# A change to a kernel

A Trainium2 kernel in raw Bass. Each change is traced through the code before it is run; then its result is given, and at the end why.

## The inputs

From the reference program:

~~~python
kernel_name = 'mk_flamingo_gated_d1_seqx_r4_f6b77b'
~~~

The reference program's inputs, by name, type and shape:

~~~text
x: float32 [8, 256, 512]
ctx_2048: float32 [8, 256, 512]
mask_SxS2_bc0: bool [256, 256]
mask_BxS2_bk0: bool [8, 256]
g_xattn: float32 [1]
g_ffn: float32 [1]
L0_xattn_Wq: float32 [512, 512]
L0_xattn_bq: float32 [512]
L0_xattn_Wk: float32 [128, 512]
L0_xattn_bk: float32 [128]
L0_xattn_Wv: float32 [128, 512]
L0_xattn_bv: float32 [128]
L0_xattn_Wo: float32 [512, 512]
L0_xattn_bo: float32 [512]
L0_ffn_gate: float32 [8, 512]
L0_ffn_expert_bias: float32 [8]
L0_ffn_w1: float32 [8, 256, 512]
L0_ffn_w2: float32 [8, 512, 256]
L0_ffn_w3: float32 [8, 256, 512]
L0_ffn_shared_w1: float32 [256, 512]
L0_ffn_shared_w2: float32 [512, 256]
L0_ffn_shared_w3: float32 [256, 512]
~~~

## The kernel

This version passes the check below. Parts that the changes do not touch are left out, as marked.

~~~python
from contextlib import ExitStack
import concourse.bass as bass
from concourse import mybir
ALU = mybir.AluOpType
ACT = mybir.ActivationFunctionType
AX_X = mybir.AxisListType.X
F32 = mybir.dt.float32
# ... lines 8 to 13 stand in the diff
D = 512
NT = L // P
DC = D // P
H = 32
HD = D // H
G = 8
R = H // G
CH = 4
E = 8
HID = 256
HC = HID // P
TILES = B * NT
UNITS = 32
LAG = 12
EPS = 1e-5
# ... lines 29 to 38 stand in the diff
def hold(eng, met, *waits):
    waits = [(s, n) for s, n in waits if not (isinstance(n, int) and n <= 0)]
    if all(isinstance(n, int) for _, n in waits):
        for s, n in waits:
            eng.wait_ge(s, n)
        return
    for _, n in waits:
        if not isinstance(n, int):
            eng.compute_val(n)
    eng.wait_ge(*met)
    for s, n in waits:
        eng.wait_ge(s, n)
def attention_phase(nc, y_d, xb_d, sc_d, gates, ident_b, w13, x, ctxT, bc_mask, bc_maskT, pad_mask, g_xattn, g_ffn, WqT, bq, WkT, bk, WvT, bv, WoT, bo,
          gateT, expert_bias, w13T, s1T, s2T, s3T, ident_in):
    with ExitStack() as ctx:
        def sb(name, shape, dt=F32):
            return ctx.enter_context(nc.sbuf_tensor(name, shape, dt))
        def sem(name):
            return ctx.enter_context(nc.semaphore(name))
# ... lines 58 to 80 left out
        a_dn = sb("a_dn", [P, DC, L])
        a_hi = sb("a_hi", [P, DC, L], F32R)
        a_lo = sb("a_lo", [P, DC, L], F32R)
# ... lines 84 to 90 left out
        x_hi = sb("x_hi", [P, DC, L], F32R)
        x_lo = sb("x_lo", [P, DC, L], F32R)
        x_bf = sb("x_bf", [P, NT, DC, P], BF16)
        x2 = sb("x2", [P, NT, D])
        k_sg = sb("k_sg", [P, 2, L], F32R)
        q_sg = sb("q_sg", [P, 2, 2, L], F32R)
        s_g = sb("s_g", [P, HC, L])
        g_hi = sb("g_hi", [P, HC, L], F32R)
        g_lo = sb("g_lo", [P, HC, L], F32R)
# ... lines 100 to 105 stand in the diff
        bv_b = sb("bv_b", [P, P])
        tgbo = sb("tgbo", [P, D])
        bq_c = sb("bq_c", [P, CH])
        bk_c = sb("bk_c", [P, 1])
# ... lines 110 to 133 left out
        psa = [ctx.enter_context(nc.psum_tensor(f"psa_{i}", [P, 512], F32)) for i in range(2)]
        psm = [ctx.enter_context(nc.psum_tensor(f"psm_{i}", [P, 512], F32)) for i in range(2)]
        s_const = sem("s_const")
        s_wraw = [sem(f"s_wraw{i}") for i in range(3)]
        s_whi = sem("s_whi")
# ... lines 139 to 144 stand in the diff
        s_c = sem("s_c")
        s_csp = sem("s_csp")
        s_ln1 = sem("s_ln1")
# ... lines 148 to 150 left out
        s_free = sem("s_free")
# ... lines 152 to 160 left out
        s_p2 = sem("s_p2")
# ... lines 162 to 171 left out
        s_an = sem("s_an")
        s_ahi = sem("s_ahi")
        s_alo = sem("s_alo")
        s_xr = sem("s_xr")
        s_xrb = sem("s_xrb")
        s_ln2 = sem("s_ln2")
# ... lines 178 to 180 left out
        s_xhi = sem("s_xhi")
        s_xbw = sem("s_xbw")
        s_eg = sem("s_eg")
# ... lines 184 to 193 stand in the diff
        raws = [[WqT, WkT, WvT], [WoT, s1T, s3T], [s2T, gateT]]
        N_W = [3, 6, 8]
        pr = probs[:, :, :].rearrange("p s n -> p (s n)")
# ... lines 197 to 200 left out
        N_PREP, N_FIRST = len(PREP), len(items(True, True, False))
# ... lines 202 to 205 left out
        def passes(eng, body, prepare):
            prepare(0, {name: k for k, (_, name) in enumerate(PREP)}, 0)
            body(0, True, True, False, N_PREP, N_PREP % 2)
            with eng.Fori(1, B - 1) as i:
                body(i, True, True, True, i * N_FULL + (BASE1 - N_FULL), BASE1 % 2)
            b7 = BASE1 + N_FULL * (B - 2)
            body(B - 1, True, False, True, b7, b7 % 2)
            body(B, False, False, True, b7 + N_LAST, (b7 + N_LAST) % 2)
        def numbered(attn, nxt, prev, base):
            order = items(attn, nxt, prev)
            idx = {name: base + k for k, (_, name) in enumerate(order)}
            par = {name: k for k, (_, name) in enumerate(order)}
            at = {u: [name for v, name in order if v == u] for u in range(UNITS)}
            return idx, par, at
# ... lines 220 to 224 left out
        def _(sp):
            def f(ap):
                return ap.bitcast(F32)
            sp.dma_start(x_in[:, :, :], x[0].rearrange("t p d -> p t d")).then_inc(s_x, 16)
            sp.dma_start(c_raw[:, :, :], ctxT[0]).then_inc(s_c, 16)
            for src, (_, n, slot) in zip(raws[0], lots[0]):
                sp.dma_start(pr[:, slot * 512:slot * 512 + n], src).then_inc(s_wraw[0], 16)
            consts = [(ident[:, :], ident_in),
                      (bq_c[:, :], bq), (bk_c[:, :], bk),
                      (bv_b[:, :], bv.partition_broadcast(P)), (tgbo[:, :], bo.partition_broadcast(P)),
                      (eb_b[:, :], expert_bias.partition_broadcast(P)),
# ... lines 236 to 242 stand in the diff
            sp.dma_start(pad_d, f(pad_f[:, :])).then_inc(s_padw, 16)
            def load_weights(lot):
                sp.wait_ge(s_wlo, N_W[lot - 1])
                for src, (_, n, slot) in zip(raws[lot], lots[lot]):
# ... lines 247 to 253 stand in the diff
                ready((s_csp, nb * 2))
                sp.dma_start(c_raw[:, :, :], ctxT[nb]).then_inc(s_c, 16)
            def store_k(nb, idx):
                ready((s_free, idx["K"] + 1))
                sp.dma_start(k_d[nb], f(k_sg[:, :, :])).then_inc(s_kw, 16)
            def store_q(nb, c, idx):
                ready((s_free, idx[f"Q{c}"] + 1))
                sp.dma_start(q_d[nb, c], f(q_sg[:, c % 2])).then_inc(s_qw[c % 2], 16)
            def load_stack(nb, c):
                ready((s_p2, nb * UNITS - UNITS + 8 * c + 8), (s_qw[c % 2], nb * 32 + 16 * (c // 2) + 16),
                      (s_kw, nb * 16 + 16))
                qs, ks = stack(qst, c), stack(kst, c)
                qv = q_d[nb, c].rearrange("(s d) w q -> w d s q", d=HD)
                kv = k_d[nb, 32 * c:32 * c + 32].rearrange("(s d) w q -> w d s q", d=HD)
                for row, w in ((0, hi), (HD, lo), (2 * HD, hi)):
                    sp.dma_start(f(qs[row:row + HD]), qv[w]).then_inc(s_stk[c], 16)
                for row, w in ((0, hi), (HD, hi), (2 * HD, lo)):
                    sp.dma_start(f(ks[row:row + HD]), kv[w]).then_inc(s_stk[c], 16)
                sp.dma_start(f(ks[ROW_PAD:ROW_PAD + 1]), pad_d[bass.ds(nb, 1)].unsqueeze(1).broadcast_to([1, 2, L]))\
                  .then_inc(s_stk[c], 16)
            def max_row(b, c, idx):
                ready((s_free, idx[f"MT{c}"] + 1))
                sp.dma_start(f(stack(qst, c)[ROW_MAX:ROW_MAX + 1]), f(mrow[:, c % 2, :])).then_inc(s_max, 16)
# ... lines 277 to 280 left out
            def load_sums(b):
                for i in range(2):
                    ready((s_aw[i], b * 32 + 32))
                sp.dma_start(den[:, :], a_d[b, :, HD, :]).then_inc(s_den, 16)
                sp.dma_start(a_dn[:, :, :].rearrange("p c q -> p (c q)"), a_d[b, :, 0:HD, :]).then_inc(s_ar, 16)
            def store_r(b):
                ready((s_rd, b + 1))
                sp.dma_start(r_d[b], rden[:, :]).then_inc(s_rw, 16)
            def load_r(b):
                ready((s_rw, b * 16 + 16))
                sp.dma_start(f(a_lo[:, :, :].rearrange("p c q -> p (c q)")),
                             r_d[b].unsqueeze(1).broadcast_to([G, HD, CH * L])).then_inc(s_rr, 16)
            def load_residual(b):
                ready((s_yw, b * 32))
                sp.dma_start(x2[:, :, :], x[b].rearrange("t p d -> p t d")).then_inc(s_xr, 16)
# ... lines 296 to 299 left out
            def store_scores(b):
                ready((s_rt, b * ROUTE + ROUTE))
                sp.dma_start(sc_d[bass.ds(b * NT, NT)].rearrange("t p e -> p t e"), sc[:, :, :]).then_inc(s_scw, 16)
# ... lines 303 to 305 left out
            def prepare(nb, idx, par):
# ... lines 307 to 315 left out
            def body(b, attn, nxt, prev, base, par0):
                idx, _, at = numbered(attn, nxt, prev, base)
                if nxt:
                    load_next(b + 1)
                if prev:
                    load_residual(b - 1)
                for u in range(UNITS):
                    if u == 2 and prev:
                        max_row(b - 1, 3, idx)
                    if u == 4 and attn:
                        load_stack(b, 2)
                    if prev and u in (4, 10, 14):
                        store_a(b - 1, {4: 1, 10: 2, 14: 3}[u])
                    if attn and u == 28:
                        store_a(b, 0)
                    if u == 9 and nxt:
                        store_k(b + 1, idx)
                    if u == 10 and attn:
                        max_row(b, 0, idx)
                    if u == 11 and attn:
                        load_stack(b, 3)
                    if nxt and u in (12, 14, 16, 18):
                        store_q(b + 1, (u - 12) // 2, idx)
                    if u == 15 and prev:
                        load_sums(b - 1)
                    if u == 17 and prev:
                        store_r(b - 1)
                    if u == 17 and attn:
                        max_row(b, 1, idx)
                    if u == 19 and prev:
                        load_r(b - 1)
                    if nxt and u == 20:
                        load_stack(b + 1, 0)
                    if u == 25 and attn:
                        max_row(b, 2, idx)
                    if u == 27 and prev:
# ... lines 352 to 362 stand in the diff
                sp.wait_ge(s, n)
        @block.gpsimd
        def _(pool):
# ... lines 366 to 373 left out
            def ready(*waits):
                hold(pool, (s_prep, 4 + E), *waits)
            for e in range(E):
                pool.dma_start(w13[:, e], w13T[e]).then_inc(s_w13, 16)
            def split_context(nb):
                ready((s_c, nb * 16 + 16))
                pool.tensor_copy(c_hi[:, :, :], c_raw[:, :, :]).then_inc(s_csp, 1)
                pool.wait_ge(s_csp, nb * 2 + 1)
                pool.tensor_tensor(c_lo[:, :, :], c_raw[:, :, :], c_hi[:, :, :].bitcast(F32), ALU.subtract)\
                    .then_inc(s_csp, 1)
            def deviation1(nb):
                pool.wait_ge(s_ln1, nb * LN + 4)
# ... lines 386 to 388 left out
            def deviation2(b, t):
                pool.wait_ge(s_ln2, b * LN2 + 3 * t + 3)
                pool.tensor_tensor(rs2[:, t:t + 1], ve2[:, t:t + 1], mhalf[:, 0:1], ALU.pow).then_inc(s_rs2, 1)
            def values(b, c, idx):
                waits = [(s_pv, b * G - G + 2 * c + 2)]
                if idx is not None:
                    waits.append((s_free, idx["V"] + 1))
                ready(*waits)
# ... lines 397 to 399 left out
            def residual_bias(b):
                pool.wait_ge(s_xr, b * 16 + 16)
                if isinstance(b, int) and b == 0:
# ... lines 403 to 418 stand in the diff
                    residual_bias(b - 1)
                if nxt:
                    deviation1(b + 1)
                    split_context(b + 1)
# ... lines 423 to 440 stand in the diff
                values(nb, 0, idx)
                values(nb, 1, None)
            def body0(b, attn, nxt, prev, base, par0):
                if isinstance(b, int) and b == 0:
                    values(0, 2, None)
                    values(0, 3, None)
                body(b, attn, nxt, prev, base, par0)
            passes(pool, body0, prepare0)
# ... lines 449 to 455 stand in the diff
                for w, n, slot in lots[lot]:
                    act.activation(w[hi][:, :], pr[:, slot * 512:slot * 512 + n], ACT.Copy).then_inc(s_whi, 1)
            high_weights(0)
            def item(name, b, n, par, idx):
                m = psm[par]
                if name in ("T0", "T1"):
                    t = int(name[1])
                    act.wait_ge(s_item, n + 1)
                    act.activation(x_hi[:, :, t * P:t * P + P], m[:, :].rearrange("p (c q) -> p c q", c=DC), ACT.Copy)\
                        .then_inc(s_thi, 1)
                elif name == "K":
                    act.wait_ge(s_item, n + 1)
                    wait(act, s_kw, b * 16)
                    act.activation(k_sg[:, hi, :], m[:, 0:L], ACT.Identity, bias=bk_c[:, 0:1]).then_inc(s_khi, 1)
                elif name[0] == "Q":
                    c = int(name[1])
                    act.wait_ge(s_item, n + 1)
                    wait(act, s_qw[c % 2], b * 32 + 16 * (c // 2))
                    act.activation(q_sg[:, c % 2, hi, :], m[:, 0:L], ACT.Identity, bias=bq_c[:, c:c + 1])\
                        .then_inc(s_qhi, 1)
                elif name[0] == "X":
                    t = int(name[1])
                    act.wait_ge(s_item, n + 1)
                    wait(act, s_xbw, b * 16)
                    mv = m[:, :].rearrange("p (c q) -> p c q", c=DC)
                    act.activation(x_bf[:, t], mv, ACT.Copy).then_inc(s_xbf, 1)
                    act.activation(x_hi[:, :, t * P:t * P + P], mv, ACT.Copy).then_inc(s_xhi, 1)
                elif name == "G1":
                    act.wait_ge(s_free, n + 1)
                    act.activation(eg[:, :, :], lg[:, :, :], ACT.Exp, scale=-1.0).then_inc(s_eg, 1)
# ... lines 486 to 492 stand in the diff
                act.activation(probs[:, v % 8, :], ps2[v % 2][:, :, :].rearrange("p h q -> p (h q)"), ACT.Exp,
                               scale=HD ** -0.5).then_inc(s_exp, 1)
            def values_out(b, g):
                act.wait_ge(s_pv, b * G + g + 1)
                wait(act, s_aw[(g // 2) % 2], b * 32 + 16 * (g // 4))
                act.activation(a_sb[:, (g // 2) % 2, g % 2, :], psa[g % 2][:, 0:L], ACT.Copy).then_inc(s_aev, 1)
            def prepare(nb, idx, par):
                for _, name in PREP:
                    item(name, nb, idx[name], idx[name] % 2, idx)
# ... lines 502 to 504 left out
            def body(b, attn, nxt, prev, base, par0):
                idx, par, at = numbered(attn, nxt, prev, base)
                for u in range(UNITS):
                    for name in at[u]:
# ... lines 509 to 516 stand in the diff
                    w = v - 6
                    if w % 4 == 0 and (attn if w >= 0 else prev):
                        values_out(b if w >= 0 else b - 1, w % UNITS // 4)
# ... lines 520 to 529 stand in the diff
            def norm1(nb):
# ... lines 531 to 537 stand in the diff
                dve.wait_ge(s_ln1, nb * LN + 3)
                dve.tensor_scalar(ve1[:, :], mv1[:, :, 1], EPS, None, ALU.add).then_inc(s_ln1, 1)
                dve.wait_ge(s_rs1, nb + 1)
                for t in range(NT):
                    dve.tensor_scalar(x_n[:, t, :], x_in[:, t, :], mv1[:, t, 0:1], rs1[:, t:t + 1],
                                      ALU.subtract, ALU.mult).then_inc(s_xn1, 1)
# ... lines 544 to 550 stand in the diff
            def norm2(b, t):
                dve.wait_ge(s_rs2, b * NT + t + 1)
                dve.tensor_scalar(x_n[:, t, :], x2[:, t, :], mv2[:, t, 0:1], rs2[:, t:t + 1],
                                  ALU.subtract, ALU.mult).then_inc(s_xn2, 1)
            def route(b):
# ... lines 556 to 563 left out
                step(dve.tensor_scalar(eg[:, :, :], eg[:, :, :], 1.0, None, ALU.add))
                step(dve.reciprocal(sg[:, :, :], eg[:, :, :]))
                step(dve.tensor_tensor(sel[:, :, :], sg[:, :, :], eb_b[:, :].unsqueeze(1).broadcast_to([P, NT, E]),
                                       ALU.add))
# ... lines 568 to 582 left out
            def item(name, b, n, par):
                m = psm[par]
                k = int(name[-1]) if name[-1].isdigit() else 0
                if name[0] == "T":
                    dve.wait_ge(s_thi, b * NT + k + 1)
                    dve.tensor_tensor(x_lo[:, :, k * P:k * P + P], m[:, :].rearrange("p (c q) -> p c q", c=DC),
                                      x_hi[:, :, k * P:k * P + P].bitcast(F32), ALU.subtract).then_inc(s_free, 1)
                elif name == "K":
                    dve.wait_ge(s_khi, b + 1)
                    dve.scalar_tensor_tensor(k_sg[:, lo, :], m[:, 0:L], bk_c[:, 0:1], k_sg[:, hi, :].bitcast(F32),
                                             ALU.add, ALU.subtract).then_inc(s_free, 1)
                elif name[0] == "Q":
                    dve.wait_ge(s_qhi, b * CH + k + 1)
                    dve.scalar_tensor_tensor(q_sg[:, k % 2, lo, :], m[:, 0:L], bq_c[:, k:k + 1],
                                             q_sg[:, k % 2, hi, :].bitcast(F32),
                                             ALU.add, ALU.subtract).then_inc(s_free, 1)
                elif name == "V":
                    dve.wait_ge(s_item, n + 1)
                    wait(dve, s_vst, b * CH)
                    dve.tensor_tensor(v_tmp[:, :, :], m[:, 0:2 * P].rearrange("p (t n) -> p t n", t=NT),
                                      bv_b[:, :].unsqueeze(1).broadcast_to([P, NT, P]), ALU.add).then_inc(s_free, 1)
                elif name[:2] == "MT":
                    dve.wait_ge(s_item, n + 1)
                    wait(dve, s_max, b * 64 + 16 * (k - 1))
                    dve.tensor_scalar(mrow[:, k % 2, :], m[0:16, 0:P], -1.0, FLOOR, ALU.mult, ALU.min)\
                        .then_inc(s_free, 1)
                elif name[0] == "W":
                    dve.wait_ge(s_item, n + 1)
                    dve.wait_ge(s_xrb, b + 1)
                    dve.scalar_tensor_tensor(x2[:, k, :], m[:, :], gates[:, 0:1], x2[:, k, :],
                                             ALU.mult, ALU.add).then_inc(s_free, 1)
                elif name[0] == "X":
                    dve.wait_ge(s_xhi, b * NT + k + 1)
                    dve.tensor_tensor(x_lo[:, :, k * P:k * P + P], m[:, :].rearrange("p (c q) -> p c q", c=DC),
                                      x_hi[:, :, k * P:k * P + P].bitcast(F32), ALU.subtract).then_inc(s_free, 1)
                elif name[0] == "G":
                    dve.wait_ge(s_item, n + 1)
# ... lines 620 to 626 stand in the diff
                                             ALU.mult, ALU.add).then_inc(s_free, 1)
            def split_weights(lot):
                k = N_W[lot - 1] if lot else 0
                for w, n, slot in lots[lot]:
                    k += 1
                    dve.wait_ge(s_whi, k)
                    dve.tensor_tensor(w[lo][:, :], pr[:, slot * 512:slot * 512 + n], w[hi][:, :].bitcast(F32),
                                      ALU.subtract).then_inc(s_wlo, 1)
            def prepare(nb, idx, par):
                norm1(nb)
                split_weights(0)
                for _, name in PREP:
                    item(name, nb, idx[name], idx[name] % 2)
                split_weights(1)
                split_weights(2)
            def body(b, attn, nxt, prev, base, par0):
                idx, par, at = numbered(attn, nxt, prev, base)
                for u in range(UNITS):
                    if attn:
                        g, w = u // 4, u % 4
                        c = g // 2
                        dve.wait_ge(s_p1, b * UNITS + u + 1)
# ... lines 649 to 655 stand in the diff
                        dve.reciprocal(rden[:, :], den[:, :]).then_inc(s_rd, 1)
# ... lines 657 to 664 stand in the diff
                        if name[0] == "W":
                            norm2_stats(b - 1, int(name[1]), idx[name])
# ... lines 667 to 673 stand in the diff
        def _(pe):
            def split_mm(outp, a, w, start=True, stop=True, flip=False):
                n = len(a[0])
                k = 0
                for c in range(n):
                    for i, j in ((hi, hi), (hi, lo), (lo, hi)):
                        last = pe.matmul(outp, a[i][c], w[j][c], start=(k == 0), stop=(k == 3 * n - 1))
                        k += 1
                return last
# ... lines 683 to 686 left out
            def item(name, b, n, par, idx):
                m = psm[par]
                wait(pe, s_free, n - 1)
                k = int(name[-1]) if name[-1].isdigit() else 0
                if name[0] in "TX" :
                    if name[0] == "T":
                        pe.wait_ge(s_xn1, b * NT + k + 1)
                    else:
                        pe.wait_ge(s_xn2, b * NT + k + 1)
                    for c in range(DC):
                        last = pe.transpose(m[:, c * P:c * P + P], x_n[:, k, c * P:c * P + P], ident[:, :])
                elif name == "K":
                    pe.wait_ge(s_csp, b * 2 + 2)
                    last = split_mm(m[:, 0:L], cols(Wk, P, 0, P), toks(c_hi, c_lo, 0, L))
                elif name == "V":
                    for t in range(NT):
                        last = split_mm(m[:, t * P:t * P + P], toks(c_hi, c_lo, t * P, t * P + P), cols(Wv, P, 0, P))
                elif name[0] == "Q":
                    pe.wait_ge(s_free, idx["T1"] + 1)
                    last = split_mm(m[:, 0:L], cols(Wq, D, k * P, k * P + P), toks(x_hi, x_lo, 0, L))
                elif name[:2] == "MT":
# ... lines 708 to 714 stand in the diff
                elif name[0] == "G":
# ... lines 716 to 728 stand in the diff
                    pe.wait_ge(s_stk[c], (b * 7 + 7) * 16)
                wait(pe, s_mx, b * UNITS + u - 1)
                qs, ks = stack(qst, c), stack(kst, c)
# ... lines 732 to 743 stand in the diff
                    pe.wait_ge(s_max, (b * CH + c + 1) * 16)
                wait(pe, s_exp, b * UNITS + v - 1)
# ... lines 746 to 754 stand in the diff
                    pe.wait_ge(s_vst, b * CH + g // 2 + 1)
                wait(pe, s_aev, b * G + g - 1)
                o = psa[g % 2]
                for kc in range(NT):
                    for j in range(R):
                        slot = (4 * g + 2 * (j // 2) + kc) % 8
                        last = pe.matmul(o[32 * j:32 * j + 32, 0:L], v_st[:, kc, g, :],
                                         probs[:, slot, (j % 2) * L:(j % 2) * L + L], start=(kc == 0), stop=(kc == 1))
                last.then_inc(s_pv, 1)
            def prepare(nb, idx, par):
                pe.wait_ge(s_wlo, N_W[0])
# ... lines 766 to 786 stand in the diff
def expert_phase(nc, y_d, xb_d, sc_d, gates, ident_b, w13, w2T, out):
    LAG_T, LAG_D = 2, 3
    with ExitStack() as ctx:
        def sb(name, shape, dt=F32):
            return ctx.enter_context(nc.sbuf_tensor(name, shape, dt))
        def sem(name):
            return ctx.enter_context(nc.semaphore(name))
        w2 = sb("w2", [P, E, HC, D], BF16)
# ... lines 795 to 799 left out
        hidT = sb("hidT", [P, 2, HC, P], BF16)
        res = sb("res", [P, 2, D])
        ps_h = [ctx.enter_context(nc.psum_tensor(f"ps_h{i}", [P, 2, HID], F32)) for i in range(4)]
        ps_t = [ctx.enter_context(nc.psum_tensor(f"ps_t{i}", [P, HC, P], BF16)) for i in range(2)]
        ps_o = [ctx.enter_context(nc.psum_tensor(f"ps_o{i}", [P, D], F32)) for i in range(2)]
# ... lines 805 to 818 left out
        K = 2 * E
        block = ctx.enter_context(nc.Block())
        def passes(eng, body):
            body(0, True, False)
            with eng.Fori(1, TILES // 2) as i:
                body(i, True, True)
            body(TILES // 2, False, True)
        @block.sync
        def _(sp):
            def load(i, t):
                wait(sp, s_up, i * K + t * E - E)
                wait(sp, s_res, i * 2 + t - 1)
                sp.dma_start(xb[:, t], xb_d[i * 2 + t]).then_inc(s_tin[t], 16)
# ... lines 832 to 853 left out
        def _(pe):
            def products(i, k):
# ... lines 856 to 860 left out
                for c in range(DC):
                    last = pe.matmul(o, xb[:, t, c, :], w13[:, e, c, :], start=(c == 0), stop=(c == DC - 1))
                last.then_inc(s_up, 1)
            def turn(i, k):
                pe.wait_ge(s_hid, i * K + k + 1)
                wait(pe, s_hTc, i * K + k - 1)
                for c in range(HC):
                    last = pe.transpose(ps_t[k % 2][:, c, :], hid[:, k % 2, c * P:c * P + P], ident_b[:, :])
                last.then_inc(s_hT, 1)
            def down(i, k):
# ... lines 871 to 876 left out
                for c in range(HC):
                    last = pe.matmul(ps_o[t][:, :], hidT[:, k % 2, c, :], w2[:, e, c, :],
                                     start=(e == 0 and c == 0), stop=(e == E - 1 and c == HC - 1))
                last.then_inc(s_dn, 1)
            def body(i, this, last):
                for k in range(K):
                    if this:
                        products(i, k)
                    for lag, work in ((LAG_T, turn), (LAG_D, down)):
                        if this if k >= lag else last:
                            work(i if k >= lag else i - 1, (k - lag) % K)
            passes(pe, body)
        @block.scalar
        def _(act):
            def body(i, this, last):
                if not this:
                    return
                for k in range(K):
                    t, e = k // E, k % E
                    act.wait_ge(s_up, i * K + k + 1)
                    wait(act, s_hid, i * K + k - 1)
                    act.activation(up[:, k % 2, :], ps_h[k % 4][:, 0, :], ACT.Silu, scale=sc[:, t, e:e + 1])                       .then_inc(s_sl, 1)
            passes(act, body)
        @block.vector
        def _(dve):
# ... lines 902 to 916 left out
            def body(i, this, last):
                for k in range(K):
                    if this:
                        gated(i, k)
                    if this if k >= LAG_T else last:
                        turned(i if k >= LAG_T else i - 1, (k - LAG_T) % K)
                    j = k - LAG_D
                    if (j % K) % E == E - 1 and (this if j >= 0 else last):
                        result(i if j >= 0 else i - 1, j % K)
            passes(dve, body)
def build(nc, x, ctxT, bc_mask, bc_maskT, pad_mask, g_xattn, g_ffn, WqT, bq, WkT, bk, WvT, bv, WoT, bo,
# ... lines 928 to 931 left out
    with ExitStack() as ctx:
        gates = ctx.enter_context(nc.sbuf_tensor("gates", [P, 2], F32))
        ident_b = ctx.enter_context(nc.sbuf_tensor("ident_b", [P, P], BF16))
        w13 = ctx.enter_context(nc.sbuf_tensor("w13", [P, E, DC, 2 * HID], BF16))
# ... lines 936 to 976 left out
~~~

## The check

Each version is built for the chip and then run in the instruction-level simulator with its race detector on. The run must end, and the outputs must be finite and agree with the reference within bounds. A version can fail by a data race, a semaphore race, a deadlock, NaN or inf, wrong values, a read of memory that it has not written, or a refusal by the build. The simulator fills memory that was never written with NaN and refuses most reads of bytes that still belong to an earlier tile.

## Change 1, to the kernel above

~~~diff
--- before.py
+++ after.py
@@ -8,6 +8,7 @@
 F32R = mybir.dt.float32r
 BF16 = mybir.dt.bfloat16
 U8 = mybir.dt.uint8
+I32 = mybir.dt.int32
 P = 128
 B = 8
 L = 256
@@ -29,10 +30,10 @@
 MASKED = -1e30
 FLOOR = 1e25
 ROW_PAD, ROW_MAX, STACK = 48, 49, 50
-PREP = [(5, "T0"), (6, "T1"), (8, "K"), (12, "Q0"), (14, "Q1"), (16, "Q2"), (18, "Q3"), (19, "V")]
+PREP = [(7, "T0"), (8, "T1"), (10, "K"), (12, "Q0"), (14, "Q1"), (16, "Q2"), (18, "Q3"), (19, "V")]
 MAXT = [(9, "MT0"), (17, "MT1"), (25, "MT2")]
-TAIL = [(1, "MT3"), (22, "W0"), (23, "W1"), (26, "X0"), (27, "X1"), (28, "G0"), (28, "G1"),
-        (29, "H0"), (30, "H1"), (31, "D0"), (31, "D1")]
+TAIL = [(1, "MT3"), (23, "W0"), (24, "W1"), (26, "X0"), (27, "X1"), (28, "H0"), (29, "H1"),
+        (30, "G0"), (30, "G1"), (31, "D0"), (31, "D1")]
 def items(attn, nxt, prev):
     got = (MAXT if attn else []) + (PREP if nxt else []) + (TAIL if prev else [])
     return sorted(got, key=lambda x: x[0])
@@ -100,6 +101,13 @@
         mneg = sb("mneg", [P, NT, L], BF16)
         mnegT = sb("mnegT", [P, NT, L], BF16)
         m_u8 = x2[:, 0, :].bitcast(U8)[:, 0:2 * NT * L].rearrange("p (w t k) -> p w t k", w=2, t=NT)
+        row0 = x2[:, 0, :].bitcast(U8)[:, 2 * NT * L:2 * NT * L + L]
+        unlike = x_bf[:, :, :, :].rearrange("p t c q -> p (t c q)")[:, 0:NT * L].rearrange("p (t k) -> p t k", t=NT)
+        pad01 = x2[0:B, 1, 0:L]
+        ones_b = sb("ones_b", [P, B], BF16)
+        differs = sb("differs", [P, 1], BF16)
+        general = sb("general", [B, 1], I32)
+        same = sb("same", [B, 1])
         pad_u8 = sb("pad_u8", [B, L], U8)
         pad_f = sb("pad_f", [B, L], F32R)
         ident = sb("ident", [P, P])
@@ -139,6 +147,8 @@
         s_wlo = sem("s_wlo")
         s_prep = sem("s_prep")
         s_cprep = sem("s_cprep")
+        s_same = sem("s_same")
+        s_count = sem("s_count")
         s_gate = sem("s_gate")
         s_padw = sem("s_padw")
         s_x = sem("s_x")
@@ -184,10 +194,13 @@
         s_rt = sem("s_rt")
         s_scw = sem("s_scw")
         s_silu = sem("s_silu")
-        s_gsp = sem("s_gsp")
+        s_act = sem("s_act")
+        s_ghi = sem("s_ghi")
+        s_glo = sem("s_glo")
         s_yw = sem("s_yw")
         s_w13 = sem("s_w13")
         hi, lo = 0, 1
+        N_CONST = 12
         lots = [[(Wq, DC * D, 0), (Wk, DC * P, 4), (Wv, DC * P, 5)],
                 [(Wo, DC * D, 0), (S1, DC * HID, 4), (S3, DC * HID, 6)],
                 [(S2, HC * D, 0), (Gt, DC * E, 2)]]
@@ -236,7 +249,7 @@
                       (gates[:, 0:1], g_xattn.partition_broadcast(P)), (gates[:, 1:2], g_ffn.partition_broadcast(P)),
                       (m_u8[:, 0], bc_mask.rearrange("(t p) k -> p t k", p=P)),
                       (m_u8[:, 1], bc_maskT.rearrange("(t p) k -> p t k", p=P)),
-                      (pad_u8[:, :], pad_mask)]
+                      (row0, bc_mask[0].partition_broadcast(P)), (pad_u8[:, :], pad_mask)]
             for dst, src in consts:
                 sp.dma_start(dst, src).then_inc(s_const, 16)
             sp.wait_ge(s_cprep, 3)
@@ -247,7 +260,7 @@
                     sp.dma_start(pr[:, slot * 512:slot * 512 + n], src).then_inc(s_wraw[lot], 16)
             load_weights(1)
             def ready(*waits):
-                hold(sp, (s_const, 16 * 11), *waits)
+                hold(sp, (s_const, 16 * N_CONST), *waits)
             def load_next(nb):
                 ready((s_xn1, nb * NT))
                 sp.dma_start(x_in[:, :, :], x[nb].rearrange("t p d -> p t d")).then_inc(s_x, 16)
@@ -352,11 +365,10 @@
                         store_xb(b - 1, idx)
                     if nxt and u == 28:
                         load_stack(b + 1, 1)
-                    if u == 30 and prev:
-                        store_scores(b - 1)
                     if u == 31 and prev:
                         store_y(b - 1, 0, idx)
                         store_y(b - 1, 1, idx)
+                        store_scores(b - 1)
             passes(sp, body, prepare)
             for s, n in ((s_yw, 32 * B), (s_xbw, 16 * B), (s_scw, 16 * B), (s_kw, 16 * B), (s_rw, 16 * B),
                          (s_qw[0], 32 * B), (s_qw[1], 32 * B), (s_aw[0], 32 * B), (s_aw[1], 32 * B)):
@@ -403,16 +415,6 @@
                     pool.wait_ge(s_cprep, 4)
                 pool.tensor_tensor(x2[:, :, :], x2[:, :, :], tgbo[:, :].unsqueeze(1).broadcast_to([P, NT, D]), ALU.add)\
                     .then_inc(s_xrb, 1)
-            def low_values(b):
-                pool.wait_ge(s_ahi, b + 1)
-                pool.tensor_tensor(a_lo[:, :, :], a_dn[:, :, :], a_hi[:, :, :].bitcast(F32), ALU.subtract)\
-                    .then_inc(s_alo, 1)
-            def split_hidden(b, h, idx):
-                ready((s_free, idx[f"H{h}"] + 1))
-                pool.tensor_copy(g_hi[:, h, :], s_g[:, h, :]).then_inc(s_gsp, 1)
-                pool.wait_ge(s_gsp, b * 4 + 2 * h + 1)
-                pool.tensor_tensor(g_lo[:, h, :], s_g[:, h, :], g_hi[:, h, :].bitcast(F32), ALU.subtract)\
-                    .then_inc(s_gsp, 1)
             def body(b, attn, nxt, prev, base, par0):
                 idx, _, at = numbered(attn, nxt, prev, base)
                 if prev:
@@ -423,18 +425,13 @@
                 if prev and attn:
                     values(b, 2, None)
                     values(b, 3, None)
-                if prev:
-                    low_values(b - 1)
                 if nxt:
                     values(b + 1, 0, idx)
                 if prev:
                     deviation2(b - 1, 0)
                     deviation2(b - 1, 1)
-                    split_hidden(b - 1, 0, idx)
                 if nxt:
                     values(b + 1, 1, None)
-                if prev:
-                    split_hidden(b - 1, 1, idx)
             def prepare0(nb, idx, par):
                 deviation1(nb)
                 split_context(nb)
@@ -449,7 +446,7 @@
             pool.wait_ge(s_w13, 16 * E)
         @block.scalar
         def _(act):
-            act.wait_ge(s_const, 16 * 11)
+            act.wait_ge(s_const, 16 * N_CONST)
             act.activation(gates[:, :], gates[:, :], ACT.Tanh).then_inc(s_gate, 1)
             def high_weights(lot):
                 act.wait_ge(s_wraw[lot], 16 * len(lots[lot]))
@@ -486,7 +483,7 @@
                 elif name[0] == "H":
                     h = int(name[1])
                     act.wait_ge(s_item, n + 1)
-                    act.activation(s_g[:, h, :], m[:, 0:L], ACT.Silu).then_inc(s_silu, 1)
+                    act.activation(s_g[:, h, :], m[:, 0:L], ACT.Tanh, scale=0.5).then_inc(s_silu, 1)
             def exps(b, v):
                 act.wait_ge(s_p2, b * UNITS + v + 1)
                 wait(act, s_pv, b * G + (v - 8) // 4 + 1)
@@ -509,8 +506,14 @@
                         nb = b - 1 if (u, name) in TAIL else b + 1
                         item(name, nb, idx[name], (par0 + par[name]) % 2, idx)
                     if u == 21 and prev:
-                        act.wait_ge(s_an, b)
-                        act.activation(a_hi[:, :, :], a_dn[:, :, :], ACT.Copy).then_inc(s_ahi, 1)
+                        for t in range(NT):
+                            act.wait_ge(s_an, b * NT - NT + t + 1)
+                            act.activation(a_hi[:, :, t * P:t * P + P], a_dn[:, :, t * P:t * P + P], ACT.Copy)\
+                                .then_inc(s_ahi, 1)
+                    if u in (29, 30) and prev:
+                        h = u - 29
+                        act.wait_ge(s_free, idx[f"H{h}"] + 1)
+                        act.activation(g_hi[:, h, :], s_g[:, h, :], ACT.Copy).then_inc(s_ghi, 1)
                     v = u - LAG
                     if attn if v >= 0 else prev:
                         exps(b if v >= 0 else b - 1, v % UNITS)
@@ -520,10 +523,20 @@
             passes(act, body, prepare)
         @block.vector
         def _(dve):
-            dve.wait_ge(s_const, 16 * 11)
+            dve.wait_ge(s_const, 16 * N_CONST)
+            dve.memset(ones_b[:, :], 1.0).then_inc(s_same, 1)
+            dve.tensor_tensor(unlike, m_u8[:, 0], row0.unsqueeze(1).broadcast_to([P, NT, L]), ALU.not_equal).then_inc(s_same, 1)
+            dve.wait_ge(s_same, 2)
+            dve.tensor_reduce(differs[:, :], unlike, mybir.AxisListType.XY, ALU.max).then_inc(s_same, 1)
             dve.tensor_scalar(mneg[:, :, :], m_u8[:, 0], MASKED, None, ALU.mult).then_inc(s_cprep, 1)
             dve.tensor_scalar(mnegT[:, :, :], m_u8[:, 1], MASKED, None, ALU.mult).then_inc(s_cprep, 1)
-            dve.tensor_scalar(pad_f[:, :], pad_u8[:, :], MASKED, None, ALU.mult).then_inc(s_cprep, 1)
+            dve.wait_ge(s_count, 1)
+            dve.tensor_copy(general[:, :], psa[0][0:B, 0:1]).then_inc(s_same, 1)
+            dve.tensor_scalar(same[:, :], psa[0][0:B, 0:1], 0.0, None, ALU.is_equal).then_inc(s_same, 1)
+            dve.wait_ge(s_same, 5)
+            dve.scalar_tensor_tensor(pad01, row0[0:B], same[:, 0:1], pad_u8[:, :], ALU.mult, ALU.max).then_inc(s_same, 1)
+            dve.wait_ge(s_same, 6)
+            dve.tensor_scalar(pad_f[:, :], pad01, MASKED, None, ALU.mult).then_inc(s_cprep, 1)
             dve.wait_ge(s_gate, 1)
             dve.tensor_scalar(tgbo[:, :], tgbo[:, :], gates[:, 0:1], None, ALU.mult).then_inc(s_cprep, 1)
             dve.tensor_copy(ident_b[:, :], ident[:, :]).then_inc(s_cprep, 1)
@@ -531,7 +544,7 @@
                 dve.wait_ge(s_x, nb * 16 + 16)
                 for t in range(NT):
                     dve.bn_stats(st1[:, t, :], x_in[:, t, :]).then_inc(s_ln1, 1)
-                hold(dve, (s_const, 16 * 11), (s_ln1, nb * LN + 2))
+                hold(dve, (s_const, 16 * N_CONST), (s_ln1, nb * LN + 2))
                 for t in range(NT):
                     last = dve.bn_aggr(mv1[:, t, :], st1[:, t, :])
                 last.then_inc(s_ln1, 1)
@@ -544,7 +557,7 @@
             def norm2_stats(b, t, n):
                 dve.wait_ge(s_free, n + 1)
                 dve.bn_stats(st2[:, t, :], x2[:, t, :]).then_inc(s_ln2, 1)
-                hold(dve, (s_const, 16 * 11), (s_ln2, b * LN2 + 3 * t + 1))
+                hold(dve, (s_const, 16 * N_CONST), (s_ln2, b * LN2 + 3 * t + 1))
                 dve.bn_aggr(mv2[:, t, :], st2[:, t, :]).then_inc(s_ln2, 1)
                 dve.wait_ge(s_ln2, b * LN2 + 3 * t + 2)
                 dve.tensor_scalar(ve2[:, t:t + 1], mv2[:, t, 1:2], EPS, None, ALU.add).then_inc(s_ln2, 1)
@@ -620,7 +633,11 @@
                     dve.tensor_copy(lg[:, k, :], m[:, 0:E]).then_inc(s_free, 1)
                 elif name[0] == "H":
                     dve.wait_ge(s_silu, b * HC + k + 1)
-                    dve.tensor_tensor(s_g[:, k, :], m[:, L:2 * L], s_g[:, k, :], ALU.mult).then_inc(s_free, 1)
+                    dve.scalar_tensor_tensor(s_g[:, k, :], s_g[:, k, :], 1.0, m[:, 0:L], ALU.add, ALU.mult)\
+                        .then_inc(s_act, 1)
+                    dve.wait_ge(s_act, b * HC + k + 1)
+                    dve.scalar_tensor_tensor(s_g[:, k, :], m[:, L:2 * L], 0.5, s_g[:, k, :], ALU.mult, ALU.mult)\
+                        .then_inc(s_free, 1)
                 elif name[0] == "D":
                     dve.wait_ge(s_item, n + 1)
                     dve.scalar_tensor_tensor(x2[:, k, :], m[:, :], gates[:, 1:2], x2[:, k, :],
@@ -649,7 +666,7 @@
                         h = R * (g % 2) + 2 * (w % 2)
                         dve.tensor_reduce(mx[:, c % 2, h:h + 2, w // 2], ps1[u % 2][:, :, :], AX_X, ALU.max)\
                             .then_inc(s_mx, 1)
-                    if u == 3 and nxt:
+                    if u == 4 and nxt:
                         norm1(b + 1)
                     if u == 17 and prev:
                         dve.wait_ge(s_den, b * 16)
@@ -657,8 +674,20 @@
                     if u == 20 and prev:
                         dve.wait_ge(s_rr, b * 16)
                         dve.wait_ge(s_ar, b * 16)
-                        dve.tensor_tensor(a_dn[:, :, :], a_dn[:, :, :], a_lo[:, :, :].bitcast(F32), ALU.mult)\
-                            .then_inc(s_an, 1)
+                        for t in range(NT):
+                            half = a_dn[:, :, t * P:t * P + P]
+                            dve.tensor_tensor(half, half, a_lo[:, :, t * P:t * P + P].bitcast(F32), ALU.mult)\
+                                .then_inc(s_an, 1)
+                    if u == 21 and prev:
+                        for t in range(NT):
+                            dve.wait_ge(s_ahi, b * NT - NT + t + 1)
+                            dve.tensor_tensor(a_lo[:, :, t * P:t * P + P], a_dn[:, :, t * P:t * P + P],
+                                              a_hi[:, :, t * P:t * P + P].bitcast(F32), ALU.subtract).then_inc(s_alo, 1)
+                    if u in (30, 31) and prev:
+                        h = u - 30
+                        dve.wait_ge(s_ghi, b * HC - HC + h + 1)
+                        dve.tensor_tensor(g_lo[:, h, :], s_g[:, h, :], g_hi[:, h, :].bitcast(F32), ALU.subtract)\
+                            .then_inc(s_glo, 1)
                     for name in at[u]:
                         nb = b if (u, name) in MAXT else b - 1 if (u, name) in TAIL else b + 1
                         item(name, nb, idx[name], (par0 + par[name]) % 2)
@@ -667,7 +696,7 @@
                     if u == 24 and prev:
                         norm2(b - 1, 0)
                         norm2(b - 1, 1)
-                    if u == 29 and prev:
+                    if u == 31 and prev:
                         route(b - 1)
             passes(dve, body, prepare)
         @block.tensor
@@ -708,7 +737,7 @@
                     pe.wait_ge(s_mx, b * UNITS + 8 * k + 8)
                     last = pe.transpose(m[0:16, 0:P], mx[:, k % 2].rearrange("p h t -> p (h t)"), ident[:, :])
                 elif name[0] == "W":
-                    pe.wait_ge(s_alo, b + 1)
+                    pe.wait_ge(s_alo, b * NT + k + 1)
                     if isinstance(b, int) and b == 0:
                         pe.wait_ge(s_wlo, N_W[2])
                     last = split_mm(m[:, :], toks(a_hi, a_lo, k * P, k * P + P), cols(Wo, D, 0, D))
@@ -716,13 +745,14 @@
                     pe.wait_ge(s_free, idx["X1"] + 1)
                     last = split_mm(m[:, 0:E], toks(x_hi, x_lo, k * P, k * P + P), cols(Gt, E, 0, E))
                 elif name[0] == "H":
+                    pe.wait_ge(s_free, idx["X1"] + 1)
                     split_mm(m[:, 0:L], cols(S1, HID, k * P, k * P + P), toks(x_hi, x_lo, 0, L))
                     last = split_mm(m[:, L:2 * L], cols(S3, HID, k * P, k * P + P), toks(x_hi, x_lo, 0, L))
                 elif name[0] == "D":
-                    pe.wait_ge(s_gsp, b * 4 + 4)
+                    pe.wait_ge(s_glo, b * HC + HC)
                     last = split_mm(m[:, :], toks(g_hi, g_lo, k * P, k * P + P, HC), cols(S2, D, 0, D, HC))
                 last.then_inc(s_item, 1)
-            def pass1(b, u):
+            def pass1(b, u, masked):
                 g, w = u // 4, u % 4
                 c, t, hp = g // 2, w // 2, w % 2
                 if u % 8 == 0:
@@ -732,12 +762,13 @@
                 o = ps1[u % 2]
                 for i in range(2):
                     h = R * (g % 2) + 2 * hp + i
-                    pe.matmul(o[:, i, :], qs[0:ROW_MAX, h, t * P:t * P + P], ks[0:ROW_MAX, g % 2, :],
-                              start=(i == 0), stop=False)
-                last = pe.matmul(o[:, :, :], ident_b[:, :], mneg[:, t:t + 1, :].broadcast_to([P, 2, L]),
-                                 start=False, stop=True)
+                    last = pe.matmul(o[:, i, :], qs[0:ROW_MAX, h, t * P:t * P + P], ks[0:ROW_MAX, g % 2, :],
+                              start=(i == 0 or not masked), stop=not masked)
+                if masked:
+                    last = pe.matmul(o[:, :, :], ident_b[:, :], mneg[:, t:t + 1, :].broadcast_to([P, 2, L]),
+                                     start=False, stop=True)
                 last.then_inc(s_p1, 1)
-            def pass2(b, v):
+            def pass2(b, v, masked):
                 g, w = v // 4, v % 4
                 c, hp, kc = g // 2, w // 2, w % 2
                 if v % 8 == 0:
@@ -746,9 +777,11 @@
                 qs, ks = stack(qst, c), stack(kst, c)
                 h = R * (g % 2) + 2 * hp
                 o = ps2[v % 2]
-                pe.matmul(o[:, :, :], ident_b[:, :], mnegT[:, kc:kc + 1, :].broadcast_to([P, 2, L]), start=True, stop=False)
+                if masked:
+                    pe.matmul(o[:, :, :], ident_b[:, :], mnegT[:, kc:kc + 1, :].broadcast_to([P, 2, L]),
+                              start=True, stop=False)
                 pe.matmul(o[:, :, :], ks[0:STACK, g % 2, kc * P:kc * P + P], qs[0:STACK, h:h + 2, :],
-                          start=False, stop=True).then_inc(s_p2, 1)
+                          start=not masked, stop=True).then_inc(s_p2, 1)
             def pv(b, g):
                 pe.wait_ge(s_exp, b * UNITS + 4 * g + 4)
                 if g % 2 == 0:
@@ -766,21 +799,30 @@
                 pe.wait_ge(s_cprep, 5)
                 for _, name in PREP:
                     item(name, nb, idx[name], idx[name] % 2, idx)
-            def body(b, attn, nxt, prev, base, par0):
-                idx, par, at = numbered(attn, nxt, prev, base)
-                for u in range(UNITS):
-                    if attn:
-                        pass1(b, u)
-                    for name in at[u]:
-                        nb = b if (u, name) in MAXT else b - 1 if (u, name) in TAIL else b + 1
-                        item(name, nb, idx[name], (par0 + par[name]) % 2, idx)
-                    v = u - LAG
-                    if attn if v >= 0 else prev:
-                        pass2(b if v >= 0 else b - 1, v % UNITS)
-                    w = v - 5
-                    if w % 4 == 0 and (attn if w >= 0 else prev):
-                        pv(b if w >= 0 else b - 1, w % UNITS // 4)
-            passes(pe, body, prepare)
+            def program(masked):
+                def body(b, attn, nxt, prev, base, par0):
+                    idx, par, at = numbered(attn, nxt, prev, base)
+                    for u in range(UNITS):
+                        if attn:
+                            pass1(b, u, masked)
+                        for name in at[u]:
+                            nb = b if (u, name) in MAXT else b - 1 if (u, name) in TAIL else b + 1
+                            item(name, nb, idx[name], (par0 + par[name]) % 2, idx)
+                        v = u - LAG
+                        if attn if v >= 0 else prev:
+                            pass2(b if v >= 0 else b - 1, v % UNITS, masked)
+                        w = v - 5
+                        if w % 4 == 0 and (attn if w >= 0 else prev):
+                            pv(b if w >= 0 else b - 1, w % UNITS // 4)
+                passes(pe, body, prepare)
+            pe.wait_ge(s_same, 3)
+            pe.matmul(psa[0][0:B, 0:1], ones_b[:, :], differs[:, :], start=True, stop=True).then_inc(s_count, 1)
+            pe.wait_ge(s_same, 5)
+            rows = pe.value_load(general[0:1, 0:1], min_val=0, max_val=P)
+            with pe.If(rows > 0):
+                program(True)
+            with pe.Else():
+                program(False)
 LN = 4
 LN2 = 6
 ROUTE = 16
~~~

### Trace

1. Hunks in order.
   - An I32 name is added.
   - PREP moves T0, T1, K to u=7, 8, 10. TAIL moves W to 23, 24, puts H at 28, 29 before G at 30.
   - New views: `row0`, `pad01` in x2, `unlike` in x_bf. New tensors: `ones_b`, `differs`, `general`, `same`.
   - New semaphores s_same, s_count, s_act, s_ghi, s_glo. N_CONST=12 with a row0 load.
   - store_scores moves to u=31. Pool loses `low_values` and `split_hidden`.
   - ACT: Silu becomes Tanh(0.5x), a_hi goes in halves, g_hi copies at u=29, 30.
   - DVE: mask test, two-step H, halved a_dn, a_lo at u=21, g_lo at u=30, 31, norm1 at 4, route at 31.
   - PE: count matmul into psa[0], `value_load`, If/Else around two programs, optional mask matmuls.

2. Constants. The list now holds ident, bq, bk, bv, bo, expert_bias, two gates, two masks, row0, pad: 12 loads, 192 increments. All printed waits use `16 * N_CONST`. The m_u8 view takes bytes 0 to 1023 of x2[:,0,:]; row0 takes 1024 to 1279 of 2048; pad01 lies in x2[:,1]. No overlap.

3. s_same by hand. Memset gives 1, not_equal gives 2, DVE waits 2, the reduce gives 3. PE waits 3, multiplies ones_b [128,8] by differs [128,1] into psa[0][0:8,0:1], and s_count becomes 1. DVE waits 1, writes general (4) and same (5), waits 5, writes pad01 (6), waits 6, writes pad_f, and s_cprep becomes 3. All s_same increments are from the DVE, a strict FIFO engine per the Trainium skill's PSUM page, so no count can be met by a different set. Does the start cycle? PE needs nothing else before its matmul, and SP waits on s_cprep 3 after issuing all constants. It does not.

4. Operand legality. The matmul is bf16 by bf16 into fp32 PSUM, M=8, N=1. The DVE reads PSUM once per instruction and writes SBUF. In pad01 both SBUF inputs start at partition 0. The reduction is a max of 0/1 values, exact in bf16. The count is 0 to 128, inside `max_val=P`, and every row of general holds it.

5. Are the borrowed buffers overwritten early? load_residual(0) writes x2 from SP after `sp.wait_ge(s_cprep, 3)`, which follows the last read of m_u8, row0 and pad01. x_bf is written by ACT only at X0 and X1, after an s_item from PE, and PE passed s_same 3 and 5 first. psa[0] is next written by pv, after `pe.wait_ge(s_same, 5)`, when both DVE reads are complete.

6. The unmasked program. If every row equals row 0, the mask depends on the key alone, and `row0*same` max pad enters pad_f, which the stacks carry at ROW_PAD. pass1 uses rows 0 to 48 and pass2 rows 0 to 49, so both include it. In pass1 two matmuls with start=True share a bank. The second clears only written bits, not data, per the Trainium skill on PSUM, and nothing accumulates afterwards. pass2 is one matmul with start=True. In the masked program the flags are as before, and same=0 leaves pad alone.

7. Control flow. Only PE branches; exactly one program runs, with the same increments on s_p1, s_item, s_p2, s_pv. `numbered` keeps no state between programs. How the builder caches values across the two branches is not shown.

8. SP order: K is now at u=10 but store_k stays at u=9. SP waits there for DVE's u=10. Does that need a later SP action? K needs s_csp (Pool) and s_khi (ACT). PE through u=10 runs pass2 up to v=30 of the earlier batch, whose s_max came from max_row at u=2. ACT's values_out g=6 needs store_a(1), issued at u=4. max_row(b,0) is needed only by pass2 v=0 at u=12. No cycle.

9. a_hi and a_lo, middle b=3, batch 2. DVE u=20 raises s_an to 5, 6. ACT u=21 waits `b * NT - NT + t + 1` = 5, 6 and raises s_ahi to 5, 6; DVE u=21 waits the same. W0 waits s_alo 2*2+0+1=5, W1 waits 6. The DVE overwrites a_lo[t] only after the multiply that read it, through s_an and s_ahi. For b=1 the numbers are 1, 2; for b=8, 15, 16. ACT before u=21 needs only p2 up to v=8, which PE issues at u=20 with s_mx from DVE u=18. This closes.

10. H. PE now waits X1 in s_free before H, so x_lo is complete. Tanh reads m[:,0:L] and raises s_silu, then DVE reads the bank: no overlap. The first step gives (tanh+1)*h1, the second 0.5*h3*that, equal to silu(h1)*h3. Each has one PSUM input. s_act counts b*2+k+1 with batch b-1: 1, 2 first, 15, 16 last. s_free rises after the second read of the bank, so reuse two items later is safe.

11. g_hi, g_lo, route. ACT u=29: H1 tanh, then g_hi(0) on s_free of H0 (DVE u=28). DVE u=30: g_lo(0), then G0, G1. ACT u=30: exp on G1, then g_hi(1). DVE u=31: the pass1 reduce (issued before D on PE), g_lo(1) raises s_glo to 2 per batch, then PE's D0 passes. Could ACT's g_hi copy of the next batch overtake D's read? It waits s_free of H, which follows PE's H, behind D in order. s_g likewise: D waited for g_lo's read. No cycle, no race.

12. Moved waits. Pool's deviation2 follows values(b+1,0), which needs V at u=19 and pv g=1 at u=21, so norm2 at u=24 is fed. x_n at u=24 is overwritten after T1's s_thi. norm1 at u=4 still precedes T0 at 7. store_scores waits for all ROUTE steps, which DVE runs after D1; SP has nothing pending there that DVE needs. s_gsp has no printed waiter left.

13. Weighing. No ordering, count or value fault appears. The riskiest new access is the early PE use of psa[0] and the register load of general, closed by `pe.wait_ge(s_same, 5)`. What stays open is builder behaviour for If/Else around Fori and the unprinted lines. The forecast is a pass.

Verdict before the run: it passes the check (chance of passing: 82 in 100).

### Result

The version passed the check.

## Why change 1 passed

A near version failed with a data race:

~~~text
RaceCondition: Single-core race (core 0)
READ(x_hi) without proper synchronization with prior op WRITE(x_hi) which is Activation instruction #94, but this READ is only synchronized with Activation instructions through #90.
Prior Instruction I-1091 : ACT Activation out=[dt.float32r@x_hi_set+128:[[1024, 128], [256, 4], [1, 128]]] in=[dt.float32@psm_0_set:[[512, 128], [1, 512]], 0, 1, 0] func=ActivationFunctionType.Copy  update:S[s_xhi]++1
[cut]
~~~

From that version to this one:

~~~diff
--- before.py
+++ after.py
@@ -746,4 +746,5 @@
                     last = split_mm(m[:, 0:E], toks(x_hi, x_lo, k * P, k * P + P), cols(Gt, E, 0, E))
                 elif name[0] == "H":
+                    pe.wait_ge(s_free, idx["X1"] + 1)
                     split_mm(m[:, 0:L], cols(S1, HID, k * P, k * P + P), toks(x_hi, x_lo, 0, L))
                     last = split_mm(m[:, L:2 * L], cols(S3, HID, k * P, k * P + P), toks(x_hi, x_lo, 0, L))
~~~

The place where the near version breaks is the new order of `TAIL`. H0 moves from behind G1 to directly behind X1, and both H items read all of `x_hi` and `x_lo` through `toks(x_hi, x_lo, 0, L)`.

PE's general wait, `wait(pe, s_free, n - 1)`, guards the reuse of a `psm` bank. H0's n is `idx["X1"] + 1`, so that wait asks for `idx["X1"]`: X0 is freed, X1 need not be. In the old order the G branch, issued first, held `pe.wait_ge(s_free, idx["X1"] + 1)` and covered H.

The change adds that same line to the H branch. It covers both tensors: DVE's X1 subtract waits `s_xhi` at `b * NT + k + 1`, so ACT's `x_hi` copy is complete before that subtract raises `s_free`.

The near version differs by this line alone. Its message names the write as the ACT Copy into `x_hi_set+128` from `psm_0`, updating `s_xhi`, which is X1's half. The read was ordered with ACT only through #90, not #94. The reader is cut from the message; likely it is an H0 matmul, since H1's own `n - 1` already asks for `idx["X1"] + 1`.

The deciding rule, a read needing a wait that covers its writer, comes from the message; the counts come from the code.

On a chip. No chip run of this version is shown, and a pass in the simulator leaves that open.

The trace in hindsight. Step 10 decided it: "PE now waits X1 in s_free before H". That is the protecting line, but the step concludes only that "x_lo is complete". It does not carry the wait through `s_xhi` to `x_hi`, the tensor in the message, and does not count that H0's bank wait stops at `idx["X1"]`. Step 13 ranks psa[0] and general as riskiest; the near version's run points to H0 instead.

Step 8 says too much with "needed only by pass2 v=0": DVE's MT2 at u=25 also waits `s_max` at `b * 64 + 16`, which max_row(b,0) raises. Step 9's "needs only p2 up to v=8" likewise leaves out the `s_pv` wait in `exps`, which PE's pv at u=17 meets. MT2 comes after u=12 and that pv comes before u=20, so both findings of no cycle stand. 

The pass settles, for the simulator, the doubt in steps 7 and 13 about If/Else around Fori being built. One run takes one branch, and which one is not shown; the other is not run there. Step 13's remark on unprinted lines remains open as reading.

To carry over. When pipeline items are reordered, recount for each moved item which waits it inherited from the items that used to precede it. A bank-reuse wait such as `n - 1` may stop one item short of the data the moved item reads.
